# Phase-1 to phase-2 handover of a fused triangle-multiplication kernel: last B block kept in SBUF and stored in slices, last gate projections deferred, early partial products, pools laid out again

A Trainium2 kernel in Tile, reviewed for correctness before it was run.

## The reference

~~~python
import numpy as np
import jax
import jax.numpy as jnp
def _softmax(x, axis=-1):
    return jax.nn.softmax(x, axis=axis)
def _gelu(x):
    return jax.nn.gelu(x, approximate=True)
def _silu(x):
    return jax.nn.silu(x)
def _sigmoid(x):
    return jax.nn.sigmoid(x)
def _layernorm(x, axis=-1, eps=1e-5):
    m = jnp.mean(x, axis=axis, keepdims=True)
    v = jnp.var(x, axis=axis, keepdims=True)
    return (x - m) / jnp.sqrt(v + eps)
def _scatter_add(tgt, idx, src, axis=0):
    return tgt.at[idx].add(src)
def _segment_sum(src, seg, n):
    return jax.ops.segment_sum(src, seg, n)
kernel_name = 'mk_conv_seq_d2_conv_nhwc128_bca9bd'
def setup_inputs(seed: int = 0):
    np.random.seed(seed)
    _w = jnp.asarray
    def _rec_inputs():
        import jax
        import jax.numpy as jnp
        _gk = jax.random.key(seed)
        x = -0.0003482 + 1 * jax.random.normal(jax.random.fold_in(_gk, 1), (1, 384, 384, 128), jnp.float32)
        return x
    x = _rec_inputs()
    def _L0_conv_setup():
        import jax, jax.numpy as jnp
        import numpy as np
        EPS = 1e-05
        def _layernorm(x, g, b):
            mu = jnp.mean(x, axis=-1, keepdims=True)
            var = jnp.var(x, axis=-1, keepdims=True)
            return (x - mu) * jax.lax.rsqrt(var + EPS) * g + b
        def _linear(x, W, b):
            return jnp.einsum('...i,oi->...o', x, W) + b
        key = jax.random.key(seed)
        ks = jax.random.split(key, 16)
        B, L, D = (1, 384, 128)
        s = 1.0 / np.sqrt(D)
        inp = {'z': jax.random.normal(ks[0], (B, L, L, D), dtype=jnp.float32), 'norm_g': jnp.ones((D,), jnp.float32), 'norm_b': jnp.zeros((D,), jnp.float32), 'Wa': jax.random.uniform(ks[1], (D, D), jnp.float32, -s, s), 'ba': jax.random.uniform(ks[2], (D,), jnp.float32, -s, s), 'Wb': jax.random.uniform(ks[3], (D, D), jnp.float32, -s, s), 'bb': jax.random.uniform(ks[4], (D,), jnp.float32, -s, s), 'Wga': jax.random.uniform(ks[5], (D, D), jnp.float32, -s, s), 'bga': jax.random.uniform(ks[6], (D,), jnp.float32, -s, s), 'Wgb': jax.random.uniform(ks[7], (D, D), jnp.float32, -s, s), 'bgb': jax.random.uniform(ks[8], (D,), jnp.float32, -s, s), 'Wo': jax.random.uniform(ks[9], (D, D), jnp.float32, -s, s), 'bo': jax.random.uniform(ks[10], (D,), jnp.float32, -s, s), 'Wgo': jax.random.uniform(ks[11], (D, D), jnp.float32, -s, s), 'bgo': jax.random.uniform(ks[12], (D,), jnp.float32, -s, s), 'normo_g': jnp.ones((D,), jnp.float32), 'normo_b': jnp.zeros((D,), jnp.float32)}
        return inp
    _L0_conv_all = _L0_conv_setup()
    _L0_conv_in = {k: v for k, v in _L0_conv_all.items() if k in ('norm_g', 'norm_b', 'Wa', 'ba', 'Wb', 'bb', 'Wga', 'bga', 'Wgb', 'bgb', 'Wo', 'bo', 'Wgo', 'bgo', 'normo_g', 'normo_b', )}
    del _L0_conv_all
    def _L1_conv_setup():
        import jax, jax.numpy as jnp
        import numpy as np
        LN_EPS = 1e-05
        def _layer_norm(x, scale, bias):
            mu = jnp.mean(x, axis=-1, keepdims=True)
            var = jnp.mean(jnp.square(x - mu), axis=-1, keepdims=True)
            return (x - mu) * jax.lax.rsqrt(var + LN_EPS) * scale + bias
        key = jax.random.key(seed)
        ks = jax.random.split(key, 8)
        B, N, C, H = (1, 384, 128, 128)
        s_in = 1.0 / np.sqrt(C)
        s_h = 1.0 / np.sqrt(H)
        return {'pair': jax.random.normal(ks[0], (B, N, N, C), jnp.float32), 'W_left': jax.random.normal(ks[1], (C, H), jnp.float32) * s_in, 'b_left': jnp.zeros((H,), jnp.float32), 'W_right': jax.random.normal(ks[2], (C, H), jnp.float32) * s_in, 'b_right': jnp.zeros((H,), jnp.float32), 'W_gate': jax.random.normal(ks[3], (C, H), jnp.float32) * s_in, 'b_gate': jnp.zeros((H,), jnp.float32), 'W_eq': jax.random.normal(ks[4], (C, H), jnp.float32) * s_in, 'b_eq': jnp.zeros((H,), jnp.float32), 'W_out': jax.random.normal(ks[5], (H, C), jnp.float32) * s_h, 'b_out': jnp.zeros((C,), jnp.float32), 'ln_scale': jnp.ones((C,), jnp.float32), 'ln_bias': jnp.zeros((C,), jnp.float32)}
    _L1_conv_all = _L1_conv_setup()
    _L1_conv_in = {k: v for k, v in _L1_conv_all.items() if k in ('W_left', 'b_left', 'W_right', 'b_right', 'W_gate', 'b_gate', 'W_eq', 'b_eq', 'W_out', 'b_out', 'ln_scale', 'ln_bias', )}
    del _L1_conv_all
    return {
        "x": x,
        "L0_conv_norm_g": _L0_conv_in["norm_g"],
        "L0_conv_norm_b": _L0_conv_in["norm_b"],
        "L0_conv_Wa": _L0_conv_in["Wa"],
        "L0_conv_ba": _L0_conv_in["ba"],
        "L0_conv_Wb": _L0_conv_in["Wb"],
        "L0_conv_bb": _L0_conv_in["bb"],
        "L0_conv_Wga": _L0_conv_in["Wga"],
        "L0_conv_bga": _L0_conv_in["bga"],
        "L0_conv_Wgb": _L0_conv_in["Wgb"],
        "L0_conv_bgb": _L0_conv_in["bgb"],
        "L0_conv_Wo": _L0_conv_in["Wo"],
        "L0_conv_bo": _L0_conv_in["bo"],
        "L0_conv_Wgo": _L0_conv_in["Wgo"],
        "L0_conv_bgo": _L0_conv_in["bgo"],
        "L0_conv_normo_g": _L0_conv_in["normo_g"],
        "L0_conv_normo_b": _L0_conv_in["normo_b"],
        "L1_conv_W_left": _L1_conv_in["W_left"],
        "L1_conv_b_left": _L1_conv_in["b_left"],
        "L1_conv_W_right": _L1_conv_in["W_right"],
        "L1_conv_b_right": _L1_conv_in["b_right"],
        "L1_conv_W_gate": _L1_conv_in["W_gate"],
        "L1_conv_b_gate": _L1_conv_in["b_gate"],
        "L1_conv_W_eq": _L1_conv_in["W_eq"],
        "L1_conv_b_eq": _L1_conv_in["b_eq"],
        "L1_conv_W_out": _L1_conv_in["W_out"],
        "L1_conv_b_out": _L1_conv_in["b_out"],
        "L1_conv_ln_scale": _L1_conv_in["ln_scale"],
        "L1_conv_ln_bias": _L1_conv_in["ln_bias"],
    }
def reference(x, L0_conv_norm_g, L0_conv_norm_b, L0_conv_Wa, L0_conv_ba, L0_conv_Wb, L0_conv_bb, L0_conv_Wga, L0_conv_bga, L0_conv_Wgb, L0_conv_bgb, L0_conv_Wo, L0_conv_bo, L0_conv_Wgo, L0_conv_bgo, L0_conv_normo_g, L0_conv_normo_b, L1_conv_W_left, L1_conv_b_left, L1_conv_W_right, L1_conv_b_right, L1_conv_W_gate, L1_conv_b_gate, L1_conv_W_eq, L1_conv_b_eq, L1_conv_W_out, L1_conv_b_out, L1_conv_ln_scale, L1_conv_ln_bias):
    import jax
    import jax.numpy as jnp
    def _L0_conv_ref(z, norm_g, norm_b, Wa, ba, Wb, bb, Wga, bga, Wgb, bgb, Wo, bo, Wgo, bgo, normo_g, normo_b):
        import jax, jax.numpy as jnp
        import numpy as np
        EPS = 1e-05
        def _layernorm(x, g, b):
            mu = jnp.mean(x, axis=-1, keepdims=True)
            var = jnp.var(x, axis=-1, keepdims=True)
            return (x - mu) * jax.lax.rsqrt(var + EPS) * g + b
        def _linear(x, W, b):
            return jnp.einsum('...i,oi->...o', x, W) + b
        z_n = _layernorm(z, norm_g, norm_b)
        a = _linear(z_n, Wa, ba) * jax.nn.sigmoid(_linear(z_n, Wga, bga))
        b = _linear(z_n, Wb, bb) * jax.nn.sigmoid(_linear(z_n, Wgb, bgb))
        x = jnp.einsum('bijd,bjkd->bikd', a, b)
        x = _layernorm(x, normo_g, normo_b)
        return z + _linear(x, Wo, bo) * jax.nn.sigmoid(_linear(z_n, Wgo, bgo))
    def _L1_conv_ref(pair, W_left, b_left, W_right, b_right, W_gate, b_gate, W_eq, b_eq, W_out, b_out, ln_scale, ln_bias):
        import jax, jax.numpy as jnp
        import numpy as np
        LN_EPS = 1e-05
        def _layer_norm(x, scale, bias):
            mu = jnp.mean(x, axis=-1, keepdims=True)
            var = jnp.mean(jnp.square(x - mu), axis=-1, keepdims=True)
            return (x - mu) * jax.lax.rsqrt(var + LN_EPS) * scale + bias
        left = pair @ W_left + b_left
        right = pair @ W_right + b_right
        gate = jax.nn.sigmoid(pair @ W_gate + b_gate)
        left = left + (pair @ W_eq + b_eq)
        right_sum = jnp.sum(right, axis=2, keepdims=True)
        out = left * right_sum
        out = out * gate
        out = out @ W_out + b_out
        return _layer_norm(out + pair, ln_scale, ln_bias)
    def _gn(v, G=32, eps=1e-5):
        B_, H_, W_, C_ = v.shape
        g = v.reshape(B_, H_, W_, G, C_ // G)
        m = jnp.mean(g, axis=(1, 2, 4), keepdims=True)
        s = jnp.var(g, axis=(1, 2, 4), keepdims=True)
        return ((g - m) / jnp.sqrt(s + eps)).reshape(v.shape)
    def _ln_c(v, eps=1e-6):
        m = jnp.mean(v, axis=-1, keepdims=True)
        s = jnp.var(v, axis=-1, keepdims=True)
        return (v - m) / jnp.sqrt(s + eps)
    def _ln_t(v, eps=1e-5):
        m = jnp.mean(v, axis=-1, keepdims=True)
        s = jnp.var(v, axis=-1, keepdims=True)
        return (v - m) / jnp.sqrt(s + eps)
    def _to_tokens(v):
        B_, H_, W_, C_ = v.shape
        return v.reshape(B_, H_ * W_, C_)
    def _from_tokens(t, like):
        return t.reshape(like.shape)
    x = _L0_conv_ref(x, L0_conv_norm_g, L0_conv_norm_b, L0_conv_Wa, L0_conv_ba, L0_conv_Wb, L0_conv_bb, L0_conv_Wga, L0_conv_bga, L0_conv_Wgb, L0_conv_bgb, L0_conv_Wo, L0_conv_bo, L0_conv_Wgo, L0_conv_bgo, L0_conv_normo_g, L0_conv_normo_b)
    x = _L1_conv_ref(x, L1_conv_W_left, L1_conv_b_left, L1_conv_W_right, L1_conv_b_right, L1_conv_W_gate, L1_conv_b_gate, L1_conv_W_eq, L1_conv_b_eq, L1_conv_W_out, L1_conv_b_out, L1_conv_ln_scale, L1_conv_ln_bias)
    return x
_drawn_inputs = setup_inputs
def setup_inputs(seed=0):
    import zlib
    import numpy as np
    out = dict(_drawn_inputs(seed))
    spreads = {'L0_conv_norm_g': (1.0, 0.2),
     'L0_conv_norm_b': (0.0, 0.1),
     'L0_conv_normo_g': (1.0, 0.2),
     'L0_conv_normo_b': (0.0, 0.1),
     'L1_conv_b_left': (0.0, 0.1),
     'L1_conv_b_right': (0.0, 0.1),
     'L1_conv_b_gate': (0.0, 0.1),
     'L1_conv_b_eq': (0.0, 0.1),
     'L1_conv_b_out': (0.0, 2.0),
     'L1_conv_ln_scale': (1.0, 0.2),
     'L1_conv_ln_bias': (0.0, 0.1)}
    factors = {'L0_conv_bga': 3.422, 'L0_conv_bgb': 3.918, 'L0_conv_bgo': 4.098}
    for name, (base, spread) in spreads.items():
        noise = np.random.default_rng([zlib.crc32(name.encode()), seed]).standard_normal(out[name].shape)
        drawn = base * np.exp(spread * noise) if base else spread * noise
        out[name] = jnp.asarray(drawn.astype(out[name].dtype))
    for name, factor in factors.items():
        out[name] = (out[name] * factor).astype(out[name].dtype)
    return out
~~~

## The kernel before

This version passed the check below.

~~~python
from contextlib import ExitStack
import concourse.bass as bass
import concourse.tile as tile
from concourse import mybir
from concourse.masks import make_identity
from concourse._compat import with_exitstack
FP = mybir.dt.float32
AF = mybir.ActivationFunctionType
ALU = mybir.AluOpType
AX = mybir.AxisListType
PSUM = bass.MemoryType.PSUM
DRAM = bass.MemoryType.DRAM
EPS = 1e-5
@with_exitstack
def kernel_body(ctx: ExitStack, tc: tile.TileContext, ins, out: bass.AP):
    nc = tc.nc
    ctx.enter_context(tc.manual_schedule())
    P = 128
    x = ins["x"][0]
    N, C = x.shape[1], x.shape[2]
    NB = N // P
    y_out = out[0]
    const = ctx.enter_context(tc.tile_pool(name="const", bufs=1))
    dram = ctx.enter_context(tc.tile_pool(name="dram", bufs=1, space=DRAM))
    A = dram.tile([P, N, N], FP, tag="A", name="A")
    B = dram.tile([P, N, N], FP, tag="B", name="B")
    G = dram.tile([N, N, C], FP, tag="G", name="G")
    Z = dram.tile([N, N, C], FP, tag="Z", name="Z")
    X = [dram.tile([P, P, N], FP, tag=f"X{q}", name=f"X{q}") for q in range(NB)]
    def ctile(shape, name):
        return const.tile(shape, FP, tag=name, name=name)
    ident = ctile([P, P], "ident")
    make_identity(nc, ident)
    center = ctile([P, P], "center")
    mhalf = ctile([P, 16], "mhalf")
    nc.gpsimd.memset(mhalf, -0.5)
    def column(name, q=None):
        t = ctile([P, 1], "c_" + name)
        (q or nc.sync).dma_start(out=t, in_=ins[name].rearrange("(c o) -> c o", o=1))
        return t
    def rows(name, q=None):
        t = ctile([P, C], "r_" + name)
        (q or nc.sync).dma_start(out=t, in_=ins[name].partition_broadcast(P))
        return t
    def matrix(name):
        t = ctile([P, P], "m_" + name)
        nc.sync.dma_start(out=t, in_=ins[name])
        return t
    L0, L1 = "L0_conv_", "L1_conv_"
    wT, bcol = {}, {}
    w_o0 = ctile([P, P], "w_o0")
    nb_w, ob_w = ctile([P, P], "nb_w"), ctile([P, P], "ob_w")
    def over(t, n):
        return t[:, None, :].to_broadcast([P, n, C])
    CG, CX, CT, BR = 64, 16, 4, 32
    TS = CX // CT
    NT = NB * (N // CX)
    with tc.tile_pool(name="wprep", bufs=6) as wp, tc.tile_pool(name="p1x", bufs=4) as px, tc.tile_pool(name="p1s", bufs=3) as ps, tc.tile_pool(
        name="p1o", bufs=2
    ) as po, tc.tile_pool(name="p1t", bufs=2, space=PSUM) as ppt, tc.tile_pool(
        name="p1p", bufs=6, space=PSUM
    ) as ppp:
        tiles, turned, bts, gated, b_out_of = {}, {}, {}, {}, []
        def place(n):
            rb, c = divmod(n, N // CX)
            return rb * P, c * CX
        def fetch(n):
            for _ in fetch_parts(n, 1):
                pass
        def fetch_parts(n, parts):
            if n >= NT:
                return
            r0, c0 = place(n)
            xt = px.tile([P, CX, C], FP, tag="xt", name=f"xt_{n}")
            tiles[n] = {
                "x": xt,
                "st": ps.tile([P, CX, 6], FP, tag="st", name=f"st_{n}"),
                "mv": ps.tile([P, CX, 2], FP, tag="mv", name=f"mv_{n}"),
                "rstd": ps.tile([P, CX], FP, tag="rstd", name=f"rstd_{n}"),
                "off": ps.tile([P, CX], FP, tag="off", name=f"off_{n}"),
            }
            for k in range(0, CX, CX // parts):
                nc.sync.dma_start(
                    out=xt[:, k : k + CX // parts, :], in_=x[r0 : r0 + P, c0 + k : c0 + k + CX // parts, :]
                )
                yield
        def statistics(first, last):
            for k in range(first, min(last, NT * CX)):
                n, c = divmod(k, CX)
                nc.vector.bn_stats(tiles[n]["st"][:, c, :], tiles[n]["x"][:, c, :])
                nc.vector.bn_aggr(tiles[n]["mv"][:, c, :], tiles[n]["st"][:, c, :])
        def norm_factors(n, c0=0, c1=CX):
            if n >= NT:
                return
            mv, rstd, off = (tiles[n][k][:, c0:c1] for k in ("mv", "rstd", "off"))
            nc.gpsimd.tensor_scalar(rstd, mv[:, :, 1], EPS, None, ALU.add)
            nc.gpsimd.tensor_tensor(rstd, rstd, mhalf[:, 0 : c1 - c0], ALU.pow)
            nc.gpsimd.tensor_tensor(off, mv[:, :, 0], rstd, ALU.mult)
            nc.gpsimd.tensor_scalar(off, off, -1.0, None, ALU.mult)
            if c0 == 0:
                tiles[n]["zn"] = px.tile([P, CX, C], FP, tag="zn", name=f"zn_{n}", bufs=2)
        def normalise(n, t, cs=range(CT)):
            if n >= NT:
                return
            g = tiles[n]
            for c in (t * CT + k for k in cs):
                nc.scalar.activation(
                    g["zn"][:, c, :], g["x"][:, c, :], AF.Identity,
                    bias=g["off"][:, c : c + 1], scale=g["rstd"][:, c : c + 1],
                )
        def residual(n):
            if n >= NT:
                return
            r0, c0 = place(n)
            zb = po.tile([P, CX, C], FP, tag="zb", name=f"zb_{n}")
            nc.gpsimd.tensor_tensor(zb, tiles[n]["x"], over(b_out, CX), ALU.add)
            nc.gpsimd.dma_start(out=Z[r0 : r0 + P, c0 : c0 + CX, :], in_=zb)
        def turn(s):
            n, t = divmod(s, TS)
            if n >= NT:
                return
            ptr = ppt.tile([P, CT, P], FP, tag="ptr", name=f"ptr_{s}")
            for c in range(CT):
                nc.tensor.transpose(ptr[:, c, :], tiles[n]["zn"][:, t * CT + c, :], ident)
            turned[s] = ptr
        def turned_out(s):
            if s // TS >= NT:
                return
            zT = ps.tile([P, CT, P], FP, tag="zT", name=f"zT_{s}")
            nc.scalar.copy(zT, turned[s])
            turned[s] = zT
        def gate(s):
            n, t = divmod(s, TS)
            gs = gated.pop(s)
            gt = tiles[n]["gt"]
            nc.scalar.activation(gt[:, t * CT : (t + 1) * CT, :], gs, AF.Sigmoid)
            if t == TS - 1:
                r0, c0 = place(n)
                nc.gpsimd.dma_start(out=G[r0 : r0 + P, c0 : c0 + CX, :], in_=gt)
                tiles.pop(n - 1, None)
        CATCH_UP = 3 * TS
        FIRST_FACTORS = {
            0: ((1, 0, 4),), 1: ((1, 4, 8),), 2: ((1, 8, 12),), 3: ((1, 12, 16),),
            4: ((2, 0, 4),), 5: ((2, 4, 12),), 6: ((2, 12, 16),), 7: ((3, 0, 8),), 9: ((3, 8, 16),),
        }
        FIRST_RESIDUALS = {3: 0, 6: 1, 8: 2, 10: 3}
        def columns_ahead(s):
            return CX + CT * s + 2 * min(max(s - TS, 0), 2 * TS)
        def step(s):
            n, t = divmod(s, TS)
            r0, c0 = place(n)
            if t == 0:
                fetch(n + 3)
                if s >= CATCH_UP:
                    norm_factors(n + 1)
                tiles[n]["at"] = po.tile([P, CX, P], FP, tag="at", name=f"at_{n}")
                tiles[n]["gt"] = po.tile([P, CX, C], FP, tag="gt", name=f"gt_{n}")
                if c0 % CG == 0:
                    bts[n // (CG // CX)] = po.tile([P, P, CG], FP, tag="bt", name=f"bt_{n}")
            at, bt = tiles[n]["at"], bts[n // (CG // CX)]
            k0 = c0 % CG + t * CT
            zT = turned.pop(s)
            ahead = (n + 1, t - 1) if t else (n, TS - 1)
            def proj(k):
                pk = ppp.tile([P, CT, P], FP, tag="pk", name=f"p{k}_{s}")
                nc.tensor.matmul(pk, lhsT=wT[k], rhs=zT, start=True, stop=True)
                return pk
            def sigmoid(k, pg):
                sg = ps.tile([P, CT, P], FP, tag="sg", name=f"sg{k}_{s}")
                nc.scalar.activation(sg, pg, AF.Sigmoid, bias=bcol["g" + k])
                return sg
            statistics(columns_ahead(s), columns_ahead(s + 1))
            for factors in FIRST_FACTORS.get(s, ()):
                norm_factors(*factors)
            pga, pa = proj("ga"), proj("a")
            sga = sigmoid("a", pga)
            if s:
                gate(s - 1)
            if s >= CATCH_UP:
                normalise(*ahead, range(CT // 2))
            nc.vector.scalar_tensor_tensor(
                at[:, t * CT : (t + 1) * CT, :], pa, bcol["a"], sga, ALU.add, ALU.mult
            )
            if t == TS - 1:
                nc.gpsimd.dma_start(out=A[:, c0 : c0 + CX, r0 : r0 + P], in_=at)
            pgb = proj("gb")
            sgb = sigmoid("b", pgb)
            turn(s + 1)
            turned_out(s + 1)
            if s == 0:
                normalise(0, 2)
            normalise(*ahead, range(CT // 2 if s >= CATCH_UP else 0, CT))
            pb = proj("b")
            nc.vector.scalar_tensor_tensor(
                bt[:, :, k0 : k0 + CT].rearrange("d r c -> d c r"), pb, bcol["b"], sgb, ALU.add, ALU.mult
            )
            pgo = ppp.tile([P, CT, C], FP, tag="pk", name=f"pgo_{s}")
            for c in range(CT):
                nc.tensor.matmul(pgo[:, c, :], lhsT=zT[:, c, :], rhs=wT["go"], start=True, stop=True)
            gs = ps.tile([P, CT, C], FP, tag="gs", name=f"gs_{s}")
            nc.vector.tensor_tensor(gs, pgo, over(gate_bias, CT), ALU.add)
            gated[s] = gs
            if s < CATCH_UP:
                if s in FIRST_RESIDUALS:
                    residual(FIRST_RESIDUALS[s])
            elif t == 1:
                residual(n + 1)
            if k0 + CT == CG:
                b_out_of.extend((bt, r0, c0 + CX - CG, k) for k in range(0, P, BR))
            if t == TS - 1:
                store_b(len(b_out_of) if n == NT - 1 else 1)
        def store_b(pieces):
            for bt, r0, k0, r in b_out_of[:pieces]:
                nc.sync.dma_start(out=B[:, r0 + r : r0 + r + BR, k0 : k0 + CG], in_=bt[:, r : r + BR, :])
            del b_out_of[:pieces]
        def weight(k, q):
            w = wp.tile([P, P], FP, tag="w", name="w_" + k)
            q.dma_start(out=w, in_=ins[L0 + "W" + k])
            wT[k] = w
        def prepare(k):
            both = ppp.tile([P, CT, P], FP, tag="pk", name="w_" + k)
            pt, pb = both[:, 0, :], both[:, 1, :]
            nc.tensor.transpose(pt, wT[k], ident)
            raw = wp.tile([P, P], FP, tag="raw", name="raw_" + k, bufs=2)
            nc.vector.tensor_copy(raw, pt)
            scaled = ctile([P, P], "wT_" + k)
            nc.vector.tensor_scalar(scaled, raw, ng, None, ALU.mult)
            if k == "go":
                nc.tensor.matmul(pb, lhsT=nb_w, rhs=raw, start=True, stop=True)
                nc.vector.tensor_tensor(gate_bias, pb, gate_bias, ALU.add)
            else:
                nc.tensor.matmul(pb[:, 0:1], lhsT=raw, rhs=nb, start=True, stop=True)
                nc.vector.tensor_tensor(bcol[k], pb[:, 0:1], bcol[k], ALU.add)
            wT[k] = scaled
        def last_weights():
            nc.vector.tensor_copy(ob_w, ob.to_broadcast([P, P]))
            nc.vector.tensor_scalar(center, ident, -1.0 / C, None, ALU.add)
            pt = ppp.tile([P, CT, P], FP, tag="pk", name="pt_o")[:, 0, :]
            nc.tensor.transpose(pt, wT["o"], ident)
            raw, scaled = (wp.tile([P, P], FP, tag="raw", name=k + "_o", bufs=2) for k in ("raw", "scaled"))
            nc.vector.tensor_copy(raw, pt)
            nc.vector.tensor_scalar(scaled, pt, og, None, ALU.mult)
            yield
            nc.vector.tensor_tensor(w_left, w_left, w_eq, ALU.add)
            nc.vector.tensor_tensor(b_left, b_left, b_eq, ALU.add)
            yield
            both = ppp.tile([P, CT, P], FP, tag="pk", name="both_o")
            nc.tensor.matmul(both[:, 0, :], lhsT=center, rhs=scaled, start=True, stop=True)
            nc.tensor.matmul(both[:, 1, :], lhsT=ob_w, rhs=raw, start=True, stop=True)
            nc.vector.tensor_scalar(b_right, b_right, float(N), None, ALU.mult)
            nc.vector.tensor_scalar(b_off, b_off, -1.0, None, ALU.mult)
            nc.vector.tensor_copy(w_o0, both[:, 0, :])
            nc.vector.tensor_tensor(o_bias, both[:, 1, :], o_bias, ALU.add)
            nc.vector.tensor_copy(w_o0[0:1, :], o_bias[0:1, :])
        warm = wp.tile([P, 16], FP, tag="warm", name="warm", bufs=1)
        x_parts = fetch_parts(0, TS)
        next(x_parts)
        for k in ("ga", "a", "gb", "b", "go"):
            weight(k, nc.scalar)
        nc.scalar.activation(warm, mhalf, AF.Sigmoid)
        ng, nb = column(L0 + "norm_g"), column(L0 + "norm_b")
        for k in ("ga", "a", "gb", "b"):
            bcol[k] = column(L0 + "b" + k)
            if k in ("a", "b"):
                next(x_parts)
        for _ in x_parts:
            pass
        gate_bias = rows(L0 + "bgo")
        fetch(1)
        fetch(2)
        b_out, b_off = rows(L1 + "b_out"), column(L1 + "b_out")
        og, ob, o_bias = column(L0 + "normo_g"), column(L0 + "normo_b"), rows(L0 + "bo")
        weight("o", nc.sync)
        w_left, w_eq, w_right, w_gate, w_out = (
            matrix(L1 + k) for k in ("W_left", "W_eq", "W_right", "W_gate", "W_out")
        )
        b_left, b_eq, b_right, b_gate = (column(L1 + k) for k in ("b_left", "b_eq", "b_right", "b_gate"))
        ln_s, ln_b = rows(L1 + "ln_scale"), rows(L1 + "ln_bias")
        def first_quarter(t):
            statistics(t * CT, t * CT + CT)
            norm_factors(0, t * CT, t * CT + CT)
        first_quarter(0)
        normalise(0, 0)
        prepare("ga")
        prepare("a")
        turn(0)
        turned_out(0)
        first_quarter(1)
        normalise(0, 1)
        prepare("gb")
        prepare("b")
        first_quarter(2)
        nc.vector.tensor_copy(nb_w, nb.to_broadcast([P, P]))
        prepare("go")
        first_quarter(3)
        later = last_weights()
        for s in range(NT * TS):
            step(s)
            if s >= CATCH_UP:
                next(later, None)
        gate(NT * TS - 1)
    def by_third(t):
        return t.rearrange("i (q p) -> i q p", q=NB)
    sums = ctx.enter_context(tc.tile_pool(name="sums", bufs=1, reuse_waits="tile"))
    x0, s1, s2, rs0 = (sums.tile([P, NB, N], FP, tag=k, name=k) for k in ("x0", "s1", "s2", "rs0"))
    nc.gpsimd.memset(s1, 0.0)
    nc.gpsimd.memset(s2, 0.0)
    LAST, AHEAD, R = 8, 6, 4
    pl = ctx.enter_context(tc.tile_pool(name="p3l", bufs=3, reuse_waits="tile"))
    group = {}
    def load(u):
        if u % R:
            return
        xr = pl.tile([P, R, N], FP, tag="xr", name=f"xr_{u}")
        zr = pl.tile([P, R, NB, C], FP, tag="zr", name=f"zr_{u}")
        gr = pl.tile([P, R, NB, C], FP, tag="gr", name=f"gr_{u}")
        u1 = u % P
        nc.sync.dma_start(out=xr, in_=X[u // P][:, u1 : u1 + R, :])
        nc.sync.dma_start(out=gr, in_=G[u : u + R].rearrange("i (p q) c -> p i q c", q=NB))
        nc.sync.dma_start(out=zr, in_=Z[u : u + R].rearrange("i (p q) c -> p i q c", q=NB))
        g = {"x": xr, "z": zr, "g": gr}
        g["total"] = pl.tile([P, R], FP, tag="total", name=f"total_{u}", bufs=4)
        g["right"] = pl.tile([P, R], FP, tag="right", name=f"right_{u}", bufs=4)
        group[u // R] = g
    def deviation(ib, bank):
        def work(k):
            return sums.tile([P, N], FP, tag="w" + k, name=f"{k}_{ib}")
        v, t, r, sg, sd = (work(k) for k in ("v", "t", "r", "sg", "sd"))
        nc.scalar.activation(t, s1[:, ib, :], AF.Square, scale=1.0 / C)
        yield
        nc.vector.scalar_tensor_tensor(v, s2[:, ib, :], 1.0 / C, t, ALU.mult, ALU.subtract)
        nc.vector.tensor_scalar(v, v, 0.0, EPS, ALU.max, ALU.add)
        nc.scalar.activation(sg, v, AF.Sqrt)
        yield
        nc.vector.reciprocal(r, sg)
        yield
        nc.scalar.activation(t, r, AF.Square)
        nc.vector.scalar_tensor_tensor(t, t, -0.5, v, ALU.mult, ALU.mult)
        yield
        nc.vector.scalar_tensor_tensor(r, t, 1.5, r, ALU.add, ALU.mult)
        yield
        nc.vector.tensor_tensor(sd, v, r, ALU.mult)
        nc.sync.dma_start(out=X[ib][0], in_=sd)
        yield
        yield
        pr = bank(ib)
        for q in range(NB):
            nc.tensor.transpose(pr[:, q * P : (q + 1) * P], r[:, q * P : (q + 1) * P], ident)
        nc.scalar.copy(rs0[:, :, ib * P : (ib + 1) * P], pr.rearrange("p (q i) -> p q i", q=NB))
    def advance(g, n=1):
        for _ in range(n):
            next(g, None)
    with tc.tile_pool(name="p2", bufs=LAST, reuse_waits="tile") as p2, tc.tile_pool(
        name="p2s", bufs=12, reuse_waits="tile"
    ) as p2s, tc.tile_pool(name="p2p", bufs=5, space=PSUM, reuse_waits="tile") as pp2, tc.tile_pool(
        name="p2q", bufs=2, space=PSUM, reuse_waits="tile"
    ) as pq2, tc.tile_pool(name="p2t", bufs=1, space=PSUM, reuse_waits="tile") as pt2:
        factors, squares = {}, []
        def fetch(d):
            if d >= C:
                return
            ad = p2.tile([P, NB, N], FP, tag="ad", name=f"ad_{d}")
            bd = p2.tile([P, NB, N], FP, tag="bd", name=f"bd_{d}")
            nc.sync.dma_start(out=ad, in_=A[d].rearrange("(q p) i -> p q i", p=P))
            nc.sync.dma_start(out=bd, in_=B[d].rearrange("(q p) k -> p q k", p=P))
            factors[d] = ad, bd
        def add_squares():
            while squares:
                sq, ib = squares.pop()
                nc.vector.tensor_tensor(s2[:, ib, :], sq, s2[:, ib, :], ALU.add)
        def product(d, ib):
            ad, bd = factors[d]
            pm = pp2.tile([P, N], FP, tag="pm", name=f"pm_{d}_{ib}")
            for q in range(NB):
                nc.tensor.matmul(
                    pm, lhsT=ad[:, q, ib * P : (ib + 1) * P], rhs=bd[:, q, :],
                    start=(q == 0), stop=(q == NB - 1),
                )
            if d == 0:
                nc.scalar.copy(by_third(x0[:, ib, :]), pm.rearrange("i (p q) -> i q p", q=NB))
                return
            xd = p2s.tile([P, N], FP, tag="xd", name=f"xd_{d}_{ib}")
            nc.vector.tensor_tensor(
                by_third(xd), pm.rearrange("i (p q) -> i q p", q=NB), by_third(x0[:, ib, :]), ALU.subtract
            )
            add_squares()
            sq = pq2.tile([P, N], FP, tag="sq", name=f"sq_{d}_{ib}")
            nc.scalar.activation(sq, xd, AF.Square)
            squares.append((sq, ib))
            nc.gpsimd.tensor_tensor(s1[:, ib, :], s1[:, ib, :], xd, ALU.add)
            nc.sync.dma_start(out=X[ib][d], in_=xd)
        for d in range(AHEAD):
            fetch(d)
        for d in range(C - LAST):
            fetch(d + AHEAD)
            for ib in range(NB):
                product(d, ib)
        for d in range(C - LAST + AHEAD, C):
            fetch(d)
        behind = None
        for ib in range(NB):
            if ib == NB - 1:
                load(0)
                load(R)
            for d in range(C - LAST, C):
                product(d, ib)
                if behind:
                    advance(behind)
            add_squares()
            behind = deviation(
                ib, lambda b: pt2.tile([P, N], FP, tag="pr", name=f"pr_{b}")
                if b < NB - 1 else pp.tile([P, N], FP, tag="ptr", name="pr_last")
            )
        advance(behind, 2)
    with tc.tile_pool(name="p3s", bufs=4, reuse_waits="tile") as ps, tc.tile_pool(
        name="p3g", bufs=4, reuse_waits="tile"
    ) as pg3, tc.tile_pool(name="p3y", bufs=2, space=PSUM, reuse_waits="tile") as pyp, tc.tile_pool(
        name="p3p", bufs=1, space=PSUM, reuse_waits="tile"
    ) as pp:
        pairs, hs, wos = {}, {}, {}
        def of(u):
            return group[u // R], u % R
        def turn(u):
            g, i = of(u)
            ptr = pp.tile([P, N], FP, tag="ptr", name=f"ptr3_{u}")
            for q in range(NB):
                nc.tensor.transpose(ptr[:, q * P : (q + 1) * P], pairs[u][:, q, :], ident)
            pairT = ps.tile([P, N], FP, tag="pairT", name=f"pairT_{u}")
            nc.scalar.activation(pairT, ptr, AF.Identity, bias=b_off, accum_out=g["total"][:, i : i + 1])
            hs[u] = pairT
        def out_weights(u):
            g, i = of(u)
            w_o = ps.tile([P, P], FP, tag="w_o", name=f"w_o_{u}")
            nc.scalar.activation(w_o, w_out, AF.Copy, scale=g["right"][:, i : i + 1])
            wos[u] = w_o
        def gate_product(u):
            pleft, sg = hs[u]
            h = ps.tile([P, N], FP, tag="h", name=f"h_{u}", bufs=8)
            nc.vector.scalar_tensor_tensor(h, pleft, b_left, sg, ALU.add, ALU.mult)
            hs[u] = h
        def layer_1(u):
            g, i = of(u)
            if i == 0:
                g["res"] = pg3.tile([P, R, NB, C], FP, tag="res", name=f"res_{u}")
                g["st"] = pg3.tile([P, R, NB, 6], FP, tag="st3", name=f"st3_{u}")
                g["mv"] = pg3.tile([P, R, NB, 2], FP, tag="mv3", name=f"mv3_{u}")
            pf = pyp.tile([P, NB, C], FP, tag="pf", name=f"pf_{u}")
            h, w_o = hs.pop(u), wos.pop(u)
            for q in range(NB):
                nc.tensor.matmul(pf[:, q, :], lhsT=h[:, q * P : (q + 1) * P], rhs=w_o, start=True, stop=True)
            nc.vector.tensor_tensor(g["res"][:, i], pf, pairs.pop(u), ALU.add)
        def layer_0(u, v):
            now, past = 0 <= u < N, 0 <= v < N
            if now:
                g, i = of(u)
                py = pyp.tile([P, NB, C], FP, tag="py", name=f"py_{u}")
                for q in range(NB):
                    nc.tensor.matmul(
                        py[:, q, :], lhsT=g["x"][:, i, q * P : (q + 1) * P], rhs=w_o0, start=True, stop=True
                    )
                pairs[u] = ps.tile([P, NB, C], FP, tag="pair", name=f"pair_{u}", bufs=12)
            for q in range(NB):
                if now:
                    nc.vector.scalar_tensor_tensor(
                        py[:, q, :], py[:, q, :], rs0[:, q, u : u + 1], g["g"][:, i, q, :], ALU.mult, ALU.mult
                    )
                if past:
                    b, k = of(v)
                    nc.vector.bn_stats(b["st"][:, k, q, :], b["res"][:, k, q, :])
            if now:
                nc.vector.tensor_tensor(pairs[u], py, g["z"][:, i], ALU.add)
            if past:
                for q in range(NB):
                    nc.vector.bn_aggr(b["mv"][:, k, q, :], b["st"][:, k, q, :])
        def norm_factors(u):
            if u % R:
                return
            g, _ = of(u)
            rs = pg3.tile([P, R, NB], FP, tag="rs1", name=f"rs1_{u}")
            nc.gpsimd.tensor_scalar(rs, g["mv"][:, :, :, 1], EPS, None, ALU.add)
            nc.gpsimd.tensor_tensor(rs, rs, mhalf[:, 0 : R * NB].rearrange("p (r q) -> p r q", r=R), ALU.pow)
            off = pg3.tile([P, R, NB], FP, tag="off", name=f"off_{u}")
            nc.gpsimd.tensor_tensor(off, g["mv"][:, :, :, 0], rs, ALU.mult)
            nc.gpsimd.tensor_scalar(off, off, -1.0, None, ALU.mult)
            g["rs"], g["off"] = rs, off
        def normalise(u):
            g, i = of(u)
            for q in range(NB):
                nc.scalar.activation(
                    g["res"][:, i, q, :], g["res"][:, i, q, :], AF.Identity,
                    bias=g["off"][:, i, q : q + 1], scale=g["rs"][:, i, q : q + 1],
                )
        def project(u):
            pairT = hs[u]
            pleft = pyp.tile([P, N], FP, tag="pleft", name=f"pleft_{u}")
            nc.tensor.matmul(pleft, lhsT=w_left, rhs=pairT, start=True, stop=True)
            pg = pp.tile([P, 512], FP, tag="pg", name=f"pg_{u}")
            nc.tensor.matmul(pg[:, 0:N], lhsT=w_gate, rhs=pairT, start=True, stop=True)
            g = group.get(u // R - 1) if u % R == 0 else None
            if g:
                right(g, pg)
            sg = ps.tile([P, N], FP, tag="sg3", name=f"sg3_{u}")
            nc.scalar.activation(sg, pg[:, 0:N], AF.Sigmoid, bias=b_gate)
            if g:
                nc.scalar.activation(g["right"], pg[:, N : N + R], AF.Identity, bias=b_right)
            hs[u] = pleft, sg
        def right(g, pg):
            nc.tensor.matmul(pg[:, N : N + R], lhsT=w_right, rhs=g["total"], start=True, stop=True)
        def last_right(u):
            if u == N:
                g, pg = group[N // R - 1], pp.tile([P, 512], FP, tag="pg", name="pg_last")
                right(g, pg)
                nc.scalar.activation(g["right"], pg[:, N : N + R], AF.Identity, bias=b_right)
        def store(u):
            if u >= N - 2 * R:
                g, i = of(u)
                res = g["res"][:, i]
                nc.vector.tensor_tensor(res, res, over(ln_s, NB), ALU.mult)
                nc.vector.tensor_tensor(res, res, over(ln_b, NB), ALU.add)
                nc.sync.dma_start(out=y_out[u].rearrange("(p q) c -> p q c", q=NB), in_=res)
            elif u % R == 0:
                g = group.pop(u // R)
                res = g["res"].rearrange("p r q c -> p (r q) c")
                nc.gpsimd.tensor_tensor(res, res, over(ln_s, R * NB), ALU.mult)
                nc.gpsimd.tensor_tensor(res, res, over(ln_b, R * NB), ALU.add)
                nc.sync.dma_start(out=y_out[u : u + R].rearrange("i (p q) c -> p i q c", q=NB), in_=g["res"])
        stages = (
            (load, -2 * R), (gate_product, 3), (turn, 2), (out_weights, 7), (layer_1, 8), (layer_0, 0),
            (norm_factors, 12), (normalise, 13), (project, 2), (last_right, 2), (store, 17),
        )
        for u in range(N + stages[-1][1]):
            for stage, lag in stages:
                if stage is layer_0:
                    stage(u, u - 8)
                elif 0 <= u - lag < N or (stage is last_right and u - lag == N):
                    stage(u - lag)
            advance(behind)
_INS = ["x"] + [
    "L0_conv_" + k
    for k in (
        "norm_g norm_b Wa ba Wb bb Wga bga Wgb bgb Wo bo Wgo bgo normo_g normo_b".split()
    )
] + [
    "L1_conv_" + k
    for k in (
        "W_left b_left W_right b_right W_gate b_gate W_eq b_eq W_out b_out ln_scale ln_bias".split()
    )
]
_OUT = (1, 384, 384, 128)
def kernel(**inputs):
    import numpy as _np
    import concourse.bacc as _bacc
    import concourse.tile as _tile
    from concourse import mybir as _mybir
    from concourse.bass_utils import run_bass_kernel_spmd as _run
    nc = _bacc.Bacc("TRN2", target_bir_lowering=False, num_devices=1)
    arrays, args = {}, {}
    for name in _INS:
        a = _np.ascontiguousarray(inputs[name])
        arrays[f"in_{name}_dram"] = a
        args[name] = nc.dram_tensor(
            f"in_{name}_dram", a.shape, _mybir.dt.from_np(a.dtype), kind="ExternalInput"
        ).ap()
    out = nc.dram_tensor("out_0_dram", _OUT, FP, kind="ExternalOutput").ap()
    with _tile.TileContext(nc) as tc:
        kernel_body(tc, args, out)
    r = _run(nc, [arrays], core_ids=[0])
    return r.results[0]["out_0_dram"]
~~~

## The change

The change aims to shorten the seam between the projection phase and the per-channel product phase. The last 64-column block of B stays in SBUF and is stored to DRAM in 16-channel slices ahead of the fetches that need them. The output-gate projections of the last four tiles run after the main steps, with their transposed inputs parked in the finished x tiles. The first five products begin on the two row thirds of A and B that are already in DRAM, and pools on both sides of SBUF let those loads start while phase 1 drains.

~~~diff
--- before.py
+++ after.py
@@ -52,13 +52,20 @@
     nb_w, ob_w = ctile([P, P], "nb_w"), ctile([P, P], "ob_w")
     def over(t, n):
         return t[:, None, :].to_broadcast([P, n, C])
     CG, CX, CT, BR = 64, 16, 4, 32
-    TS = CX // CT
+    TS, TG = CX // CT, CG // CX
     NT = NB * (N // CX)
-    with tc.tile_pool(name="wprep", bufs=6) as wp, tc.tile_pool(name="p1x", bufs=4) as px, tc.tile_pool(name="p1s", bufs=3) as ps, tc.tile_pool(
-        name="p1o", bufs=2
-    ) as po, tc.tile_pool(name="p1t", bufs=2, space=PSUM) as ppt, tc.tile_pool(
+    S2 = (NT - TG) * TS
+    acc = ctx.enter_context(tc.tile_pool(name="acc", bufs=1, reuse_waits="tile"))
+    acc = acc.tile([P, 4, NB, N], FP, tag="acc", name="acc")
+    held = ExitStack()
+    pb_held = held.enter_context(tc.tile_pool(name="p1bh", bufs=1))
+    with tc.tile_pool(name="wprep", bufs=6) as wp, tc.tile_pool(name="p1s", bufs=3) as ps, tc.tile_pool(
+        name="p1g", bufs=2
+    ) as pgt, tc.tile_pool(name="p1x", bufs=4) as px, tc.tile_pool(name="p1a", bufs=2) as pa_, tc.tile_pool(
+        name="p1b", bufs=1, side="right"
+    ) as pb_, tc.tile_pool(name="p1t", bufs=2, space=PSUM) as ppt, tc.tile_pool(
         name="p1p", bufs=6, space=PSUM
     ) as ppp:
         tiles, turned, bts, gated, b_out_of = {}, {}, {}, {}, []
         def place(n):
@@ -111,9 +118,10 @@
         def residual(n):
             if n >= NT:
                 return
             r0, c0 = place(n)
-            zb = po.tile([P, CX, C], FP, tag="zb", name=f"zb_{n}")
+            zb = acc.rearrange("p a q n -> p (a q n)")[:, (n % 2) * CX * C : (n % 2 + 1) * CX * C]
+            zb = zb.rearrange("p (x c) -> p x c", x=CX)
             nc.gpsimd.tensor_tensor(zb, tiles[n]["x"], over(b_out, CX), ALU.add)
             nc.gpsimd.dma_start(out=Z[r0 : r0 + P, c0 : c0 + CX, :], in_=zb)
         def turn(s):
             n, t = divmod(s, TS)
@@ -125,9 +133,13 @@
             turned[s] = ptr
         def turned_out(s):
             if s // TS >= NT:
                 return
-            zT = ps.tile([P, CT, P], FP, tag="zT", name=f"zT_{s}")
+            if s < S2:
+                zT = ps.tile([P, CT, P], FP, tag="zT", name=f"zT_{s}")
+            else:
+                n, t = divmod(s, TS)
+                zT = tiles[n]["x"][:, t * CT : (t + 1) * CT, :]
             nc.scalar.copy(zT, turned[s])
             turned[s] = zT
         def gate(s):
             n, t = divmod(s, TS)
@@ -137,8 +149,19 @@
             if t == TS - 1:
                 r0, c0 = place(n)
                 nc.gpsimd.dma_start(out=G[r0 : r0 + P, c0 : c0 + CX, :], in_=gt)
                 tiles.pop(n - 1, None)
+        def gate_project(s):
+            n, t = divmod(s, TS)
+            if t == 0:
+                tiles[n]["gt"] = pgt.tile([P, CX, C], FP, tag="gt", name=f"gt_{n}")
+            zT = turned[s]
+            pgo = ppp.tile([P, CT, C], FP, tag="pk", name=f"pgo_{s}")
+            for c in range(CT):
+                nc.tensor.matmul(pgo[:, c, :], lhsT=zT[:, c, :], rhs=wT["go"], start=True, stop=True)
+            gs = ps.tile([P, CT, C], FP, tag="gs", name=f"gs_{s}")
+            nc.vector.tensor_tensor(gs, pgo, over(gate_bias, CT), ALU.add)
+            gated[s] = gs
         CATCH_UP = 3 * TS
         FIRST_FACTORS = {
             0: ((1, 0, 4),), 1: ((1, 4, 8),), 2: ((1, 8, 12),), 3: ((1, 12, 16),),
             4: ((2, 0, 4),), 5: ((2, 4, 12),), 6: ((2, 12, 16),), 7: ((3, 0, 8),), 9: ((3, 8, 16),),
@@ -152,15 +175,14 @@
             if t == 0:
                 fetch(n + 3)
                 if s >= CATCH_UP:
                     norm_factors(n + 1)
-                tiles[n]["at"] = po.tile([P, CX, P], FP, tag="at", name=f"at_{n}")
-                tiles[n]["gt"] = po.tile([P, CX, C], FP, tag="gt", name=f"gt_{n}")
+                tiles[n]["at"] = pa_.tile([P, CX, P], FP, tag="at", name=f"at_{n}")
                 if c0 % CG == 0:
-                    bts[n // (CG // CX)] = po.tile([P, P, CG], FP, tag="bt", name=f"bt_{n}")
-            at, bt = tiles[n]["at"], bts[n // (CG // CX)]
+                    bts[n // TG] = ((NT - 1 - n) // TG % 2 and pb_ or pb_held).tile([P, P, CG], FP, tag="bt", name=f"bt_{n}")
+            at, bt = tiles[n]["at"], bts[n // TG]
             k0 = c0 % CG + t * CT
-            zT = turned.pop(s)
+            zT = turned[s]
             ahead = (n + 1, t - 1) if t else (n, TS - 1)
             def proj(k):
                 pk = ppp.tile([P, CT, P], FP, tag="pk", name=f"p{k}_{s}")
                 nc.tensor.matmul(pk, lhsT=wT[k], rhs=zT, start=True, stop=True)
@@ -173,9 +195,9 @@
             for factors in FIRST_FACTORS.get(s, ()):
                 norm_factors(*factors)
             pga, pa = proj("ga"), proj("a")
             sga = sigmoid("a", pga)
-            if s:
+            if 0 < s <= S2:
                 gate(s - 1)
             if s >= CATCH_UP:
                 normalise(*ahead, range(CT // 2))
             nc.vector.scalar_tensor_tensor(
@@ -193,27 +215,20 @@
             pb = proj("b")
             nc.vector.scalar_tensor_tensor(
                 bt[:, :, k0 : k0 + CT].rearrange("d r c -> d c r"), pb, bcol["b"], sgb, ALU.add, ALU.mult
             )
-            pgo = ppp.tile([P, CT, C], FP, tag="pk", name=f"pgo_{s}")
-            for c in range(CT):
-                nc.tensor.matmul(pgo[:, c, :], lhsT=zT[:, c, :], rhs=wT["go"], start=True, stop=True)
-            gs = ps.tile([P, CT, C], FP, tag="gs", name=f"gs_{s}")
-            nc.vector.tensor_tensor(gs, pgo, over(gate_bias, CT), ALU.add)
-            gated[s] = gs
+            if s < S2:
+                gate_project(s)
             if s < CATCH_UP:
                 if s in FIRST_RESIDUALS:
                     residual(FIRST_RESIDUALS[s])
             elif t == 1:
                 residual(n + 1)
-            if k0 + CT == CG:
+            if k0 + CT == CG and n < NT - 1:
                 b_out_of.extend((bt, r0, c0 + CX - CG, k) for k in range(0, P, BR))
-            if t == TS - 1:
-                store_b(len(b_out_of) if n == NT - 1 else 1)
-        def store_b(pieces):
-            for bt, r0, k0, r in b_out_of[:pieces]:
+            if t == TS - 1 and b_out_of:
+                bt, r0, k0, r = b_out_of.pop(0)
                 nc.sync.dma_start(out=B[:, r0 + r : r0 + r + BR, k0 : k0 + CG], in_=bt[:, r : r + BR, :])
-            del b_out_of[:pieces]
         def weight(k, q):
             w = wp.tile([P, P], FP, tag="w", name="w_" + k)
             q.dma_start(out=w, in_=ins[L0 + "W" + k])
             wT[k] = w
@@ -297,17 +312,20 @@
         for s in range(NT * TS):
             step(s)
             if s >= CATCH_UP:
                 next(later, None)
+        for s in range(S2, NT * TS):
+            gate_project(s)
+            if s > S2:
+                gate(s - 1)
         gate(NT * TS - 1)
+        b_held = bts[NT // TG - 1]
     def by_third(t):
         return t.rearrange("i (q p) -> i q p", q=NB)
-    sums = ctx.enter_context(tc.tile_pool(name="sums", bufs=1, reuse_waits="tile"))
-    x0, s1, s2, rs0 = (sums.tile([P, NB, N], FP, tag=k, name=k) for k in ("x0", "s1", "s2", "rs0"))
+    x0, s1, s2, rs0 = (acc[:, k] for k in range(4))
     nc.gpsimd.memset(s1, 0.0)
     nc.gpsimd.memset(s2, 0.0)
-    LAST, AHEAD, R = 8, 6, 4
-    pl = ctx.enter_context(tc.tile_pool(name="p3l", bufs=3, reuse_waits="tile"))
+    LAST, AHEAD, R, HELD = 8, 6, 4, 16
     group = {}
     def load(u):
         if u % R:
             return
@@ -323,9 +341,9 @@
         g["right"] = pl.tile([P, R], FP, tag="right", name=f"right_{u}", bufs=4)
         group[u // R] = g
     def deviation(ib, bank):
         def work(k):
-            return sums.tile([P, N], FP, tag="w" + k, name=f"{k}_{ib}")
+            return work_of.tile([P, N], FP, tag="w" + k, name=f"{k}_{ib}")
         v, t, r, sg, sd = (work(k) for k in ("v", "t", "r", "sg", "sd"))
         nc.scalar.activation(t, s1[:, ib, :], AF.Square, scale=1.0 / C)
         yield
         nc.vector.scalar_tensor_tensor(v, s2[:, ib, :], 1.0 / C, t, ALU.mult, ALU.subtract)
@@ -349,34 +367,46 @@
         nc.scalar.copy(rs0[:, :, ib * P : (ib + 1) * P], pr.rearrange("p (q i) -> p q i", q=NB))
     def advance(g, n=1):
         for _ in range(n):
             next(g, None)
-    with tc.tile_pool(name="p2", bufs=LAST, reuse_waits="tile") as p2, tc.tile_pool(
-        name="p2s", bufs=12, reuse_waits="tile"
+    with tc.tile_pool(name="p2", bufs=1, side="right", reuse_waits="tile") as p2, tc.tile_pool(
+        name="p2s", bufs=12, side="right", reuse_waits="tile"
     ) as p2s, tc.tile_pool(name="p2p", bufs=5, space=PSUM, reuse_waits="tile") as pp2, tc.tile_pool(
         name="p2q", bufs=2, space=PSUM, reuse_waits="tile"
     ) as pq2, tc.tile_pool(name="p2t", bufs=1, space=PSUM, reuse_waits="tile") as pt2:
-        factors, squares = {}, []
-        def fetch(d):
+        factors, products, squares = {}, {}, []
+        def pair_of(d):
+            return p2.tile([P, 2, NB, N], FP, tag=f"ab{d % LAST}", name=f"ab_{d}")
+        for d in reversed(range(LAST)):
+            factors[d] = pair_of(d)
+        def fetch(d, q0=0, q1=NB):
             if d >= C:
                 return
-            ad = p2.tile([P, NB, N], FP, tag="ad", name=f"ad_{d}")
-            bd = p2.tile([P, NB, N], FP, tag="bd", name=f"bd_{d}")
-            nc.sync.dma_start(out=ad, in_=A[d].rearrange("(q p) i -> p q i", p=P))
-            nc.sync.dma_start(out=bd, in_=B[d].rearrange("(q p) k -> p q k", p=P))
-            factors[d] = ad, bd
+            if d not in factors:
+                factors[d] = pair_of(d)
+            for k, of in enumerate((A, B)):
+                nc.sync.dma_start(
+                    out=factors[d][:, k, q0:q1], in_=of[d, q0 * P : q1 * P].rearrange("(q p) i -> p q i", p=P)
+                )
+        def store_held(d):
+            if d < C:
+                nc.sync.dma_start(out=B[d : d + HELD, N - P :, N - CG :], in_=b_held[d : d + HELD])
         def add_squares():
             while squares:
                 sq, ib = squares.pop()
                 nc.vector.tensor_tensor(s2[:, ib, :], sq, s2[:, ib, :], ALU.add)
-        def product(d, ib):
-            ad, bd = factors[d]
-            pm = pp2.tile([P, N], FP, tag="pm", name=f"pm_{d}_{ib}")
-            for q in range(NB):
+        def multiply(d, ib, qs):
+            ab = factors[d]
+            if 0 in qs:
+                products[d, ib] = pp2.tile([P, N], FP, tag="pm", name=f"pm_{d}_{ib}")
+            for q in qs:
                 nc.tensor.matmul(
-                    pm, lhsT=ad[:, q, ib * P : (ib + 1) * P], rhs=bd[:, q, :],
+                    products[d, ib], lhsT=ab[:, 0, q, ib * P : (ib + 1) * P], rhs=ab[:, 1, q, :],
                     start=(q == 0), stop=(q == NB - 1),
                 )
+        def product(d, ib):
+            multiply(d, ib, range(NB) if (d, ib) not in products else range(NB - 1, NB))
+            pm = products.pop((d, ib))
             if d == 0:
                 nc.scalar.copy(by_third(x0[:, ib, :]), pm.rearrange("i (p q) -> i q p", q=NB))
                 return
             xd = p2s.tile([P, N], FP, tag="xd", name=f"xd_{d}_{ib}")
@@ -388,16 +418,29 @@
             nc.scalar.activation(sq, xd, AF.Square)
             squares.append((sq, ib))
             nc.gpsimd.tensor_tensor(s1[:, ib, :], s1[:, ib, :], xd, ALU.add)
             nc.sync.dma_start(out=X[ib][d], in_=xd)
-        for d in range(AHEAD):
+        EARLY = ((0, 0), (0, 1), (0, 2), (1, 0), (1, 1))
+        fetch(0, 0, NB - 1)
+        fetch(1, 0, NB - 1)
+        store_held(0)
+        fetch(0, NB - 1)
+        fetch(1, NB - 1)
+        for d in range(2, AHEAD):
             fetch(d)
+        for d, ib in EARLY:
+            multiply(d, ib, range(NB - 1))
         for d in range(C - LAST):
             fetch(d + AHEAD)
+            if (d + AHEAD + 2 * AHEAD) % HELD == 0:
+                store_held(d + 3 * AHEAD)
             for ib in range(NB):
                 product(d, ib)
         for d in range(C - LAST + AHEAD, C):
             fetch(d)
+        held.close()
+        work_of = ctx.enter_context(tc.tile_pool(name="work", bufs=1, reuse_waits="tile"))
+        pl = ctx.enter_context(tc.tile_pool(name="p3l", bufs=3, reuse_waits="tile"))
         behind = None
         for ib in range(NB):
             if ib == NB - 1:
                 load(0)
~~~

## The check

The check is the build for the chip, then a run in the instruction-level simulator with its race detector on. The run must end, and the outputs must be finite and agree with the reference within bounds. The ways it can end:

A. it passes
B. a data race: two accesses to the same memory (SBUF, PSUM or DRAM) that nothing orders, a PSUM bank conflict among them
C. a semaphore race: a wait that different increments can meet, or an increment or clear that is not ordered with a wait and can change what the wait sees
D. deadlock or hang: instructions wait on each other for ever, whether the build finds the cycle, the simulator stops, or the run times out
E. NaN or inf turns up in an output or on the way
F. wrong values: finite, but they differ from the reference by more than the check allows
G. a read of memory that was never written or still holds another tile's data, or an access out of bounds
H. the build refuses the kernel: no space, an operand or instruction that the hardware rules do not allow, or a check of the builder such as low-precision accumulation
I. the chip stops the program with an error

## The review, before the run

**SBUF space.** Phase 1 holds about 10.7 KB of constants, 18.4 KB for `acc`, 32 KB in each of `p1bh` and `p1b`, and about 106 KB in the other pools. That is near 201,000 of roughly 213,000 bytes per partition. After `held.close()`, phase 2 peaks near 185,000 bytes. `p1bh` is the top of the left stack when it closes, since `p2` and `p2s` are on the right. Safe.

**PSUM.** Phase 2 uses 5 + 2 + 1 = 8 banks. `EARLY` opens five accumulation groups in five `pm` banks. `product` finishes each with only q=2 and `start=False`. The sixth group, (1,2), is allocated after (0,0) has been read. Safe.

**`acc` as `zb`.** The two halves cover elements 0–4095 of 4608. The Z DMA reads precede the `memset` of `s1` and `s2` in the code and lie in the same tile, so Tile orders them. Safe.

**zT parked in x.** `S2` = 68·4 = 272, and tiles 68–71 fill the four `xt` slots. The last fetch, tile 71, takes the slot of tile 67. `residual(n + 1)` runs at t=1, before `turned_out` first overwrites that tile at t=3. The later `normalise` calls read other columns, and statistics are two tiles ahead. Safe.

**Deferred gates.** `if 0 < s <= S2` covers gates 0–271. The tail loop covers 272–286, and the last call covers 287. Each is gated once.

**`bt` alternation.** (17 − g) % 2 sends group 17 to `pb_held` and group 16 to `pb_`. Four pieces are pushed per group and one is popped per tile, so group 16 is drained by tile 70. Safe.

**`ab` slots.** Pair d reuses the slot of d−8, fetched at trip d−6, after `product(d-8)`. The last eight pairs have eight slots. Deferred gates and releases all come earlier in program order, so no wait cycle appears.

**Held block of B: least trusted.** The last group is no longer pushed to `b_out_of` (`n < NT - 1`). Therefore `B[:, 256:384, 320:384]` is written only by `store_held`, 16 channels per call. All eight starts are needed: 0, 16, 32, 48, 64, 80, 96 and 112.

- `store_held(0)` is explicit and writes channels 0–15.
- In the loop the test is `(d + AHEAD + 2 * AHEAD) % HELD == 0`, so d + 18 must be a multiple of 16.
- d starts at 0, where the sum is already 18. The first hit is d = 14, which calls `store_held(32)`.
- The next hits are d = 30, 46, 62, 78 and 94, giving 48, 64, 80, 96 and 112. d = 110 gives 128, which `if d < C` drops.

A start of 16 would need d = −2, and no other line stores it. The lead of `3 * AHEAD` = 18 exceeds `HELD` = 16, so the second slice falls before the loop begins.

`B[16:32, 256:384, 320:384]` is thus never written. `fetch(16)` at d = 10 loads all of `B[16]`, including rows 256–383. No writer exists for those bytes, so nothing makes the fetch wait and there is no race to report. The DRAM tile still holds its NaN fill there.

The DMA carries the NaN into `ab`, and the q=2 matmul spreads it over columns 320–383 of `pm` for all three `ib`. From there it enters `xd`, `s1`, `s2` and X. The variance for those columns is non-finite, and so is every output row built from them.

The root is an unwritten read, but a DMA copy of filled DRAM most likely passes. The visible stop should be the non-finite value at the matmul, or later in the output.

Numerics are otherwise unchanged: the matmul order per bank is still q = 0, 1, 2.

Chances: A 2%, B 3%, C 1%, D 2%, E 60%, F 4%, G 25%, H 3%, I 0%.
Forecast: E

## The result

The version produced NaN or inf.

~~~text
NonfiniteError: B_63 has 8192 nan elements, 5.555555555555555%
~~~

## The repair

A later version passed the same check. Against the failing version:

~~~diff
--- before.py
+++ after.py
@@ -178,7 +178,9 @@
                     norm_factors(n + 1)
                 tiles[n]["at"] = pa_.tile([P, CX, P], FP, tag="at", name=f"at_{n}")
                 if c0 % CG == 0:
-                    bts[n // TG] = ((NT - 1 - n) // TG % 2 and pb_ or pb_held).tile([P, P, CG], FP, tag="bt", name=f"bt_{n}")
+                    bts[n // TG] = (pb_ if (NT - 1 - n) // TG % 2 else pb_held).tile(
+                        [P, P, CG], FP, tag="bt", name=f"bt_{n}"
+                    )
             at, bt = tiles[n]["at"], bts[n // TG]
             k0 = c0 % CG + t * CT
             zT = turned[s]
@@ -427,12 +429,13 @@
         fetch(1, NB - 1)
         for d in range(2, AHEAD):
             fetch(d)
+        store_held(HELD)
         for d, ib in EARLY:
             multiply(d, ib, range(NB - 1))
         for d in range(C - LAST):
             fetch(d + AHEAD)
-            if (d + AHEAD + 2 * AHEAD) % HELD == 0:
-                store_held(d + 3 * AHEAD)
+            if (d + 2) % HELD == 0:
+                store_held(d + 2 + HELD)
             for ib in range(NB):
                 product(d, ib)
         for d in range(C - LAST + AHEAD, C):
~~~

## Which parts matter

Each of these was run through the same check:

- only the part of the repair at lines 181 to 181 (from `bts[n // TG] = ((NT - 1 - n) // TG % 2 and pb_ or pb_held).tile([P, P,`) of the failing version: produced NaN or inf, as before
- only the part of the repair at lines 430 to 430 (from `for d, ib in EARLY:`) of the failing version: passed the check
- only the part of the repair at lines 434 to 435 (from `if (d + AHEAD + 2 * AHEAD) % HELD == 0:`) of the failing version: produced NaN or inf, as before

## Why

**The fault.** The last 64-column group of B is no longer pushed to `b_out_of`, because the push is now guarded by `if k0 + CT == CG and n < NT - 1:`. Rows 256–383 and columns 320–383 of every channel of B are therefore written only by `store_held`, whose body is `out=B[d : d + HELD, N - P :, N - CG :]`. With `HELD` = 16, the 128 channels need eight calls, at starts 0, 16, 32, 48, 64, 80, 96 and 112.

The failing version makes seven useful calls:

- `store_held(0)`, before the loop.
- In the loop, `if (d + AHEAD + 2 * AHEAD) % HELD == 0:` asks that d + 18 be a multiple of 16. At d = 0 the sum is already 18, so the first hit is d = 14, and `store_held(d + 3 * AHEAD)` stores from 32.
- The hits at d = 30, 46, 62, 78 and 94 store from 48, 64, 80, 96 and 112. At d = 110 the start is 128, which `if d < C:` drops.

A start of 16 would need d = −2. The lead of 18 channels is longer than one slice of 16, so the second slice is due before the loop begins, and no line before the loop stores it. Channels 16–31 of that corner are never written.

`fetch(d + AHEAD)` first asks for channel 16 at d = 10. It reads the whole of `B[16]`, including the NaN that the simulator puts in unwritten memory.

**The message.** One channel of B has 384 × 384 = 147,456 elements. The missing corner has 128 × 64 = 8,192, which is 5.5556 % of one channel. This matches "8192 nan elements, 5.555555555555555%", and it places the stop where one channel of B is read. Over the whole of B the hole that is never filled is 16 × 8,192 elements, about 0.69 %; at the fetch of d = 10, with only the first slice stored, it is 112 × 8,192, about 4.86 %.

**The repair.** `store_held(HELD)`, placed before the `EARLY` multiplications, writes channels 16–31 ahead of the loop and so ahead of their fetches. It alone passed the check. It cures the fault, since the missing bytes now hold the values of `b_held`, and all eight starts are made.

The other two parts each left the NaN in place when run alone, and neither is needed:

- `if (d + 2) % HELD == 0:` with `store_held(d + 2 + HELD)` is the old schedule rewritten. d + 18 and d + 2 are multiples of 16 on the same trips, and the argument is d + 18 in both.
- The conditional expression for `pb_` and `pb_held` replaces `and`/`or`. The passing run of the one-line part kept the old form, so that form was sound enough for the check.

**Not settled.** The message does not name the channel; 16 follows from the order of the fetches in the code. The suffix `_63` is not explained by anything shown.

## On a chip

It would do harm on a chip: channels 16–31 of that corner would hold whatever the DRAM held before, and the products, `s1`, `s2` and, through `accum_out` over a whole row, the outputs would be wrong, with or without a NaN, unless those bytes happened to hold the right values already. This rests on the code alone and was not run; the NaN itself is the simulator's fill.

## The review in hindsight

The review was right in cause and letter. The deciding step was to list the eight starts that `store_held` must make and then solve the loop's test for d: "A start of 16 would need d = −2, and no other line stores it." It also noticed that an unwritten region has no writer for a fetch to wait on, which closed off a race.

One step was wrong. It said "a DMA copy of filled DRAM most likely passes" and put the visible stop "at the matmul, or later in the output". The message names B, and its percentage fits one channel as the fetch reads it, so the checker objected at the read of DRAM. The review had no line of code for that guess. The path it drew through `pm`, `xd` and `s1` follows from the code but was not reached in the run.

## What to carry to other kernels

When a bulk store is cut into slices issued from inside a loop some distance ahead, write out the list of slice starts the data needs and the list the loop's test yields, from the first trip. If the lead is longer than one slice, the prologue must issue more than one slice. When a tool reports a NaN count, divide it by the percentage: the total, together with the name in the message, narrows down which access was checked, and the count can suggest the shape of the hole.
